# A change to a kernel

A Trainium2 kernel in raw Bass. Each change is traced through the code before it is run; then its result is given, and at the end why.

## The inputs

The reference program's inputs, by name, type and shape:

~~~text
L0_attn_x: float32 [8, 512, 128]
L0_attn_w_q: float32 [8, 8, 16]
L0_attn_w_k: float32 [8, 8, 16]
L0_attn_w_v: float32 [8, 8, 16]
L0_ffn_gate_w: float32 [128, 32]
L0_ffn_shared_gate_w: float32 [128, 256]
L0_ffn_shared_up_w: float32 [128, 256]
L0_ffn_shared_down_w: float32 [256, 128]
L0_ffn_routed_gate_w: float32 [32, 128, 256]
L0_ffn_routed_up_w: float32 [32, 128, 256]
L0_ffn_routed_down_w: float32 [32, 256, 128]
L0_c: float32 [8, 128]
L0_wmod: float32 [128, 768]
~~~

## The kernel

This version passes the check below. Parts that the changes do not touch are left out, as marked.

~~~python
from contextlib import ExitStack
import concourse.bass as bass
from concourse import mybir
F32 = mybir.dt.float32
BF16 = mybir.dt.bfloat16
I32 = mybir.dt.int32
ALU = mybir.AluOpType
ACT = mybir.ActivationFunctionType
AX = mybir.AxisListType
P = 128
D = 128
NB = 8
T = 512
TILES = T // P
HEADS = 16
HEAD_D = D // HEADS
E = 32
F = 256
FC = F // P
TOKENS = NB * T
PIECE = 32
PIECES = P // PIECE
BLOCKS = E + TOKENS // P - 1
PARTS = [0, E + 5, E + 12, BLOCKS]
BLOCKS_PER_LOAD = 8
SPARES, SPARES_FROM, SPARES_AHEAD = 5, 1, 3
RING = 24
TAILS_FROM = 8
AWAKE_BEFORE_TABLE, AWAKE_AFTER_TABLE = 6, 2
WARM_FIRST, WARM_AHEAD = 5, 2
CAP = TOKENS + P
C_BASE, C_XS, C_NUM, C_GATE = 0, D, 2 * D, 2 * D + 1
ROW = C_GATE + D
GAMMA = float(D) ** -0.5
EPS = 1e-5
FLOOR = 0.25
C_ID, C_UP, C_MASK, C_HEAD = 0, P, 2 * P, 3 * P
C_COS = 4 * P
C_SIN = C_COS + T
C_REV = C_SIN + T
C_ROW = C_REV + E
C_ALL = C_ROW + 1
class At:
    def __init__(self, k, i=None, period=4):
        self.k, self.i, self.period = k, i, period
    def __add__(self, n):
        return At(self.k + n, self.i, self.period)
    def count(self, per, extra):
        c = per * self.k + extra
        return c if self.i is None else self.i * (per * self.period) + c
    @property
    def number(self):
        return self.count(1, 0)
    def turn(self, ring, per=1, extra=0):
        c = per * (self.k // ring) + extra
        return c if self.i is None else self.i * (per * self.period // ring) + c
FIRST_STEP = -2
LAST = NB - 1
HALVED = LAST - 1
GATED = HALVED
LAYER_NORMS = {norm: n for n, norm in enumerate(
    (kind, k) for b in range(FIRST_STEP, NB + 1) for kind, k in ((0, b + 2), (1, b)) if 0 <= k < NB)}
def step_uses(b):
    return [
        ("p2", b - 1, 1), ("p3", b - 1, 2), ("s0", b - 2, 3), ("down", b - 3, 1), ("n1", b + 1, 2), ("pv", b, 1),
        ("p0", b, 0), ("q0", b + 1, 2), ("q1", b + 1, 3), ("k0", b + 1, 0), ("k1", b + 1, 1), ("s1", b - 2, 2),
        ("h2", b - 2, 3), ("p1", b, 0), ("n2", b - 1, 1), ("s2", b - 2, 2), ("s3", b - 2, 0)]
DRAIN_USES = [
    ("p2", LAST, 1), ("p3", LAST, 2), ("down", LAST - 2, 0), ("s0", LAST - 1, 3), ("h2", LAST - 1, 4), ("s1", LAST - 1, 5),
    ("s2", LAST - 1, 0), ("n2", LAST, 1), ("s3", LAST - 1, 2), ("down0", LAST - 1, 6), ("s0", LAST, 3), ("down1", LAST - 1, 5),
    ("h2", LAST, 4), ("s1", LAST, 1), ("s2", LAST, 0), ("down0", LAST, 6), ("s3", LAST, 2), ("down1", LAST, 3)]
USED_BANKS = 7
def places():
    made = [use for b in range(FIRST_STEP, NB) for use in step_uses(b) if 0 <= use[1] < NB] + DRAIN_USES
    used, place = [0] * USED_BANKS, {}
    for kind, k, bank in made:
        place[kind, k] = bank, used[bank]
        used[bank] += 1
    return place, used
PLACES, USES_OF_BANK = places()
SORT_STEPS = 3 + (E.bit_length() - 1) + 19
EXPERT_STEPS = 4
def place_of(kind, b):
    return PLACES[kind, b.k]
HALF = D // 2
PROJECTED = ("q0", "q1", "k0", "k1")
def halves(ap):
    return ap.rearrange("p (i two) -> p two i", two=2)
def block_program(nc, x, w_q, w_k, w_v, gate_w, sg_w, su_w, sd_w, rg_w, ru_w, rd_w, c, wmod, table, sel, out):
    with ExitStack() as ctx:
        def sb(name, shape, dt=F32):
            return ctx.enter_context(nc.sbuf_tensor(name, shape, dt))
        def sem(name):
            return ctx.enter_context(nc.semaphore(name))
        bank = [ctx.enter_context(nc.psum_tensor(f"bank{n}", [P, 512], F32)) for n in range(8)]
        gates = nc.dram_tensor("gates", (NB, 2 * D), F32).ap()
        sorted_rows = nc.dram_tensor("sorted_rows", ((E + 1) * CAP + P * PIECE, ROW), F32).ap()
# ... lines 98 to 100 left out
        w_v_full = sb("w_v_full", [P, D])
        w_router = sb("w_router", [P, E])
        mod_cols = sb("mod_cols", [P, 4, NB])
        ident_b = sb("ident_b", [P, P], BF16)
# ... lines 105 to 110 left out
        HALF_DOWN = E // 2 * FC * D
# ... lines 112 to 115 left out
        def carver(part):
            at = [0]
            def carve(*shape):
                n = 1
                for size in shape:
                    n *= size
                piece = part[:, at[0]:at[0] + n]
                at[0] += n
                names = "abc"[:len(shape)]
                return piece.rearrange(f"p ({' '.join(names)}) -> p {' '.join(names)}", **dict(zip(names, shape)))
            return carve
# ... lines 127 to 138 left out
        def spare_w(o, m):
            return spares[o % SPARES * (PIECES - 1) + m - 1]
# ... lines 141 to 145 left out
        normed2 = carve_late(TILES, D)
        ht2 = carve_late(2, T)
        sh_tanh = carve_late(2, T // 2)
        sh_silu = carve_late(2, T // 2)
        sh_act_t = carver(carve_late(2 * FC * T // 2))(2, FC, T // 2)
        w_qk = carve_late(2, D)
        w_sd_now = carve_late(FC * D)
        gated_sd = carver(qkt[:, 0].rearrange("p a t -> p (a t)"))(LAST + 1 - GATED, FC * D)
        last_act_t = carver(qkt[:, 1].rearrange("p a t -> p (a t)"))(2, FC * T // 2)
        stats = sb("stats", [P, 2, TILES, 6])
        mean_var = sb("mean_var", [P, NB + 1, TILES, 2])
        var_eps = sb("var_eps", [P, 2, TILES])
        rstd = sb("rstd", [P, 2, TILES])
        neg_mean = sb("neg_mean", [P, TILES])
        shift = sb("shift", [P, TILES])
        neg_max = sb("neg_max", [P, TILES])
        row_sum = sb("row_sum", [P, 2, TILES])
        row_inv = sb("row_inv", [P, TILES])
        top_logit = sb("top_logit", [P, 2, TILES])
        first = sb("first", [P, TILES])
        top_exp = sb("top_exp", [P, 2, TILES])
        half_col = sb("half_col", [P, 1])
        score = sb("score", [P, 2, TILES])
        counts = sb("counts", [P, 2, E])
        own_rank = sb("own_rank", [P, TILES, E])
        rank_own = sb("rank_own", [P, TILES])
        c_cols = sb("c_cols", [P, NB])
        c_exp = sb("c_exp", [P, NB])
        c_den = sb("c_den", [P, NB])
        c_inv = sb("c_inv", [P, NB])
        c_silu = sb("c_silu", [P, NB])
        g_over = sb("g_over", [NB, 2 * D])
        g_under = sb("g_under", [NB, 2 * D])
        g_rows = sb("g_rows", [NB, 2 * D])
        n_pad = sb("n_pad", [P, E], I32)
        n_pieces = sb("n_pieces", [P, E], I32)
        PAD = E // 2
        ends = sb("ends", [P, 2, PAD + E])
        before_me = sb("before_me", [P, E])
        blocks_before = sb("blocks_before", [P, E])
        own_before = sb("own_before", [P, 1])
# ... lines 187 to 214 left out
        w_rep = carve(3, D)
        ident = tab[:, C_ID:C_ID + P]
        cosines = tab[:, C_COS:C_SIN]
        sines = tab[:, C_SIN:C_REV]
# ... lines 219 to 239 left out
        CONSTS = 9
# ... lines 241 to 243 left out
        mod_full = sem("mod_full")
        mod_out = sem("mod_out")
        g_step = sem("g_step")
        G_STEPS = 5
        gates_kept = sem("gates_kept")
        rows_full = sem("rows_full")
        warm_made = sem("warm_made")
        rows_out_done = sem("rows_out_done")
        value_gates = sem("value_gates")
        w_made = sem("w_made")
        wv_ready = sem("wv_ready")
        stat_done = [sem("stat_done_first"), sem("stat_done_second")]
        aggr_done = [sem("aggr_done_first"), sem("aggr_done_second")]
        eps_done = sem("eps_done")
        rstd_done = sem("rstd_done")
        neg_mean_done = sem("neg_mean_done")
        shift_done = sem("shift_done")
        norm1_done = sem("norm1_done")
        norm2_done = sem("norm2_done")
        b_full = [sem(f"b_full{n}") for n in range(USED_BANKS)]
        b_out = [sem(f"b_out{n}") for n in range(USED_BANKS)]
        rot_done = sem("rot_done")
        s_full = sem("s_full")
        max_done = sem("max_done")
        exp_done = sem("exp_done")
        y_full = sem("y_full")
        inv_done = sem("inv_done")
        x2_done = sem("x2_done")
        r_full = sem("r_full")
        r_step = sem("r_step")
        top_done = sem("top_done")
# ... lines 275 to 277 left out
        rank_step = sem("rank_step")
        RANK_STEPS = 6
# ... lines 280 to 298 left out
        c_act = sem("c_act")
        c_afull = sem("c_afull")
        c_aout = sem("c_aout")
        c_dfull = sem("c_dfull")
        c_dout = sem("c_dout")
        unsorted = [sem(f"unsorted{n}") for n in range(4)]
        BANK = bank[0:USED_BANKS]
        BS = bank[4:6]
        BY = bank[6]
        BR = bank[7]
        RT = bank[0:2]
        RU = bank[2:5]
        RD = bank[5:7]
        RA = bank[7]
        logits = BR[:, 0:TILES * E].rearrange("p (j e) -> p j e", e=E)
        R0 = 256
        rank_ps = BR[:, R0:R0 + (TILES + 1) * E].rearrange("p (j e) -> p j e", e=E)
        def batches(step, between=lambda: None):
            for k in range(FIRST_STEP, NB):
                step(At(k))
                if k == -1:
                    between()
        def blocks(eng, step):
            part[:] = PARTS[0:2]
            for k in range(PARTS[0] - 3, PARTS[1] + 3):
                step(At(k))
            if eng is not nc.tensor:
                eng.wait_ge(expert_done, EXPERT_STEPS)
            used = eng.value_load(used_pieces[0:1, 0:1], min_val=0, max_val=pieces_in(BLOCKS))
            for n in range(1, len(PARTS) - 1):
                with eng.If(used > pieces_in(PARTS[n])):
                    part[:] = PARTS[n:n + 2]
                    for k in range(PARTS[n] - 3, PARTS[n + 1] + 3):
                        step(At(k))
        part = [0, 0]
        def part_start():
            return part[0]
        def part_end():
            return part[1]
        def in_part(b):
            return part[0] <= b.k < part[1]
        def in_range(b, n):
            return 0 <= b.k < n
        def overflow(b):
            return b.k - E
        def pieces_in(end):
            return PIECES * (end - E)
        def landed_rows(b):
            return sum(16 * (1 if k < E else PIECES) for k in range(b.k % RING, b.k + 1, RING))
        def row_starts(engine, rows, b, n):
            _, starts = nc.values_load_multi_w_load_instructions(
                rows[0:1, b:b + n], engines=[engine], min_val=0, max_val=(E + 1) * CAP + (P - 1) * PIECE,
                skip_runtime_bounds_check_because="DVE makes them from counts of at most TOKENS rows in E experts")
            return starts
        def down_uses(b, j):
            return f"down{j // 2}" if b.k >= HALVED else "down"
        def mean_var_of(b, n):
            return mean_var[:, NB if n else b.k]
        def layer_norm_turn(b, n):
            return LAYER_NORMS[n, b.k] + 1
        block = ctx.enter_context(nc.Block())
        def load_weight_rows(engine, m):
            for n, w in enumerate((w_q, w_k, w_v)):
                engine.dma_start(w_rep[m * HALF:(m + 1) * HALF, n],
                                 w.rearrange("q d h -> q (d h)").unsqueeze(1).broadcast_to([HEAD_D, HEADS // 2, D])
                                 ).then_inc(s_weights, 16)
        @block.sync
        def _(sp):
            sp.dma_start(c_cols[:, :], c.rearrange("b d -> d b"), allow_slow_non_contiguous=True).then_inc(s_c, 16)
            def load_x(b):
                sp.dma_start(tok[:, b, :, C_BASE:C_BASE + D], x_tok[:, b]).then_inc(s_x[b], 16)
# ... lines 370 to 384 left out
            sp.dma_start(tab[:, C_REV:], table[:, C_REV:]).then_inc(s_angles, 16)
            sp.dma_start(w_router[:, :], gate_w).then_inc(s_router, 16)
            for b in range(2, NB):
                load_x(b)
# ... lines 389 to 391 left out
            def load_up(e):
                sp.dma_start(w_gu[:, e:e + 8, 0:F], rg_w[e:e + 8].rearrange("e p n -> p e n")).then_inc(s_routed_w, 16)
                sp.dma_start(w_gu[:, e:e + 8, F:2 * F], ru_w[e:e + 8].rearrange("e p n -> p e n")).then_inc(s_routed_w, 16)
            def load_down(e):
                sp.dma_start(w_down[:, e:e + 8], rd_w[e:e + 8].rearrange("e (c p) n -> p e c n", p=P)
                             ).then_inc(s_down_w[e // 8], 16)
# ... lines 398 to 419 left out
            def room_for(b):
                if b.k >= RING:
                    o = b + -RING
                    sp.wait_ge(unsorted[o.k % 4], o.turn(4, 16, 16))
            def load_first(e):
                room_for(At(e))
                sp.dma_start(rows_in[:, e % RING], sorted_rows[(E - e) * P:(E - e + 1) * P, :]
                             ).then_inc(rows_in_s[e % RING], 16)
            def blank_tails(first, end):
                for row in row_starts(mybir.EngineType.SP, tail_row, first, end - first):
                    sp.dma_start(sorted_rows[bass.ds(row, PIECE)], sorted_rows[0:PIECE]).then_inc(tails_kept, 16)
            def load_overflow(first, end):
                sp.wait_ge(tails_kept, 16 * pieces_in(end))
                for k in range(first, end):
                    room_for(At(k))
                    for m, row in enumerate(row_starts(mybir.EngineType.SP, first_row, pieces_in(k), PIECES)):
                        sp.dma_start(rows_in[m * PIECE:(m + 1) * PIECE, k % RING], sorted_rows[bass.ds(row, PIECE), :]
                                     ).then_inc(rows_in_s[k % RING], 16)
# ... lines 438 to 445 left out
            def landed(end):
                for n in range(4):
                    sp.wait_ge(unsorted[n], 16 * len(range(n, end, 4)))
# ... lines 449 to 457 left out
        def _(pool):
# ... lines 459 to 466 left out
            def gates_joined():
                pool.wait_ge(g_step, 4)
                nc.gpsimd.tensor_tensor(g_rows[:, :], g_over[:, :], g_under[:, :], ALU.add).then_inc(g_step, 1)
            def casts():
                pool.wait_ge(s_ident, 16)
                pool.wait_ge(s_masks, 16)
                for made, column in ((ident_b, C_ID), (upper_b, C_UP), (mask_b, C_MASK)):
                    nc.gpsimd.tensor_copy(made[:, :], tab[:, column:column + P]).then_inc(consts_made, 1)
# ... lines 475 to 487 left out
            def value_weights(b):
                if b.k >= 2:
                    bk, before = place_of("pv", b + -2)
                    pool.wait_ge(b_full[bk], before + 1)
                pool.wait_ge(value_gates, b.k // (NB // 2) + 1)
                if b.k == 0:
                    pool.wait_ge(w_made, 5)
                nc.gpsimd.tensor_tensor(w_value[:, b.k % 2], w_v_full[:, :], gate_rows[:, b.k], ALU.mult
                                        ).then_inc(wv_ready, 1)
            def rotate(b, m):
                for n in (2 * m, 2 * m + 1):
                    bk, before = place_of(PROJECTED[n], b)
                    pool.wait_ge(b_out[bk], before + 1)
                if b.k >= 2:
                    pool.wait_ge(s_full, b.count(TILES, -TILES))
                nc.gpsimd.tensor_tensor(qkt[:, b.k % 2, m], rope_parts[:, 2 * m], rope_parts[:, 2 * m + 1], ALU.add
                                        ).then_inc(rot_done, 1)
            def gate_down(b, dest):
                if b.k == 0:
                    pool.wait_ge(s_shared_w, 48)
                    pool.wait_ge(rows_out_done, 16 * TILES)
                elif b.k < GATED:
                    bk, before = place_of("down", b + -1)
                    pool.wait_ge(b_full[bk], before + 1)
                nc.gpsimd.tensor_tensor(dest.rearrange("p (c n) -> p c n", c=FC), w_sd[:, :, :],
                                        tok[:, b.k, 0:1, C_GATE:C_GATE + D].broadcast_to([P, FC, D]), ALU.mult
                                        ).then_inc(sd_gated, 1)
# ... lines 515 to 555 left out
            def drain():
                last = At(LAST)
                pool.wait_ge(s_full, TILES * LAST)
                for b in range(GATED, NB):
                    gate_down(At(b), gated_sd[:, b - GATED])
                for j in range(TILES):
                    scatter(last + -3, j)
                rstd_of(last, 1)
                for b in range(LAST - 2, NB):
                    for j in range(TILES):
                        scatter(At(b), j)
# ... lines 567 to 569 left out
            def block_step(b):
                o = b + -2
                if in_part(o):
                    r = o.k % 4
                    pool.wait_ge(c_dout, o.count(1, 1))
                    nc.gpsimd.indirect_dma_start(
                        out=out_rows,
                        out_offset=bass.IndirectOffsetOnAxis(ap=rows_in[:, o.k % RING, C_NUM:C_NUM + 1].bitcast(I32), axis=0),
                        in_=rows_out[:, r], in_offset=None, bounds_check=TOKENS - 1, oob_is_err=False).then_inc(unsorted[r], 16)
            blocks(nc.gpsimd, block_step)
        @block.tensor
        def _(pe):
            def keep_warm(n):
                for _ in range(n):
                    nc.tensor.matmul(BS[1][:, 0:T // 2], normed2[:, 0], normed2[:, 0:2].rearrange("p j d -> p (j d)"), start=True, stop=True)
            pe.wait_ge(warm_made, 1)
            keep_warm(WARM_FIRST)
            pe.wait_ge(s_cond, 16)
            pe.wait_ge(c_step, 3)
            for n, part in enumerate((0, 1, 3, 4)):
                of_part = wmod_sb[:, part * D:(part + 1) * D]
                for m in range(2) if n < 2 else ():
                    nc.tensor.matmul(BR[m * HALF:(m + 1) * HALF, n * NB:(n + 1) * NB], of_part[:, m::2], c_silu[:, :],
                                     start=True, stop=True)
                if n >= 2:
                    last = nc.tensor.matmul(BR[:, n * NB:(n + 1) * NB], of_part, c_silu[:, :], start=True, stop=True)
            last.then_inc(mod_full, 1)
            def gate_columns():
                pe.wait_ge(s_cond_gates, 16)
                for n, part in enumerate((2, 5)):
                    last = nc.tensor.matmul(BY[0:NB, n * D:(n + 1) * D], c_silu[:, :], wmod_sb[:, part * D:(part + 1) * D],
                                            start=True, stop=True)
                last.then_inc(gate_full, 1)
            def bank_for(kind, b):
                bk, before = place_of(kind, b)
                if before:
                    pe.wait_ge(b_out[bk], before)
                elif bk == 6:
                    pe.wait_ge(x2_done, NB)
                elif bk >= 4:
                    pe.wait_ge(exp_done, NB * TILES)
                return BANK[bk], b_full[bk]
            def read_out(kind, b):
                bk, before = place_of(kind, b)
                pe.wait_ge(b_out[bk], before + 1)
            def normed_t(b):
                pe.wait_ge(norm1_done, b.count(1, 1))
                to, full = bank_for("n1", b)
                for j in range(TILES):
                    last = nc.tensor.transpose(to[:, j * P:(j + 1) * P], normed[:, b.k % 2, j], ident)
                last.then_inc(full, 1)
            def project(b, n):
# ... lines 622 to 627 left out
                for part in range(2):
                    cols = slice(part * T // 2, (part + 1) * T // 2)
                    for m, (to, full) in enumerate(banks):
                        rows = slice(m * HALF, (m + 1) * HALF)
                        last = nc.tensor.matmul(to[:, cols], w_qk[rows, n], ht[rows, b.k % 2, cols], start=True, stop=True)
                        if part:
                            last.then_inc(full, 1)
            def project_values(b):
                pe.wait_ge(wv_ready, b.count(1, 1))
                to, full = bank_for("pv", b)
                for j in range(TILES):
                    last = nc.tensor.matmul(to[:, j * D:(j + 1) * D], ht[:, b.k % 2, j * P:(j + 1) * P],
                                            w_value[:, b.k % 2], start=True, stop=True)
                last.then_inc(full, 1)
            def scores(b, j):
                if j == 0:
                    pe.wait_ge(rot_done, b.count(2, 2))
                if b.k > 0 or j >= 2:
                    pe.wait_ge(exp_done, b.count(TILES, j - 1))
                nc.tensor.matmul(BS[j % 2][:, 0:(j + 1) * P], qkt[:, b.k % 2, 0, j * P:(j + 1) * P],
                                 qkt[:, b.k % 2, 1, 0:(j + 1) * P], start=True, stop=True)
                nc.tensor.matmul(BS[j % 2][:, j * P:(j + 1) * P], ident_b[:, :], mask_b[:, :],
                                 start=False, stop=True, skip_group_check=True).then_inc(s_full, 1)
            def probs_turned(b, j):
                pe.wait_ge(exp_done, b.count(TILES, j + 1))
                to, full = bank_for(f"p{j}", b)
                for k in range(j + 1):
                    last = nc.tensor.transpose(to[:, k * P:(k + 1) * P], probs[:, j % 2, k * P:(k + 1) * P], ident)
                last.then_inc(full, 1)
            def values(b, j):
                read_out(f"p{j}", b)
                if j == 0:
                    bk, before = place_of("pv", b)
                    pe.wait_ge(b_out[bk], before + 1)
                if j == 0 and b.k > 0:
                    pe.wait_ge(x2_done, b.count(1, 0))
                if j == 0 and b.k == 0:
                    pe.wait_ge(value_gates, 1)
                for k in range(j + 1):
                    last = nc.tensor.matmul(BY[:, j * D:(j + 1) * D], probs_t[:, j % 2, k],
                                            values_of[:, b.k % 2, k], start=(k == 0), stop=(k == j))
                last.then_inc(y_full, 1)
            def second_t(b):
                pe.wait_ge(norm2_done, b.count(1, 1))
                to, full = bank_for("n2", b)
                for j in range(TILES):
                    last = nc.tensor.transpose(to[:, j * P:(j + 1) * P], normed2[:, j], ident)
                last.then_inc(full, 1)
            def route(b):
                if b.k == 0:
                    pe.wait_ge(s_router, 16)
                    pe.wait_ge(value_gates, 2)
                read_out("n2", b)
                if b.k > 0:
                    pe.wait_ge(rank_step, b.count(RANK_STEPS, 4 - RANK_STEPS))
                for j in range(TILES):
                    last = nc.tensor.matmul(logits[:, j], ht2[:, b.k % 2, j * P:(j + 1) * P], w_router[:, :],
                                            start=True, stop=True)
                last.then_inc(r_full, 1)
            def rows_again(b):
                to, full = bank_for("h2", b)
                for j in range(TILES):
                    last = nc.tensor.transpose(to[:, j * P:(j + 1) * P], ht2[:, b.k % 2, j * P:(j + 1) * P], ident)
                last.then_inc(full, 1)
            def rank(b):
                pe.wait_ge(onehot_done, b.count(1, 1))
                nc.tensor.matmul(rank_ps, upper_b[:, :], onehot[:, b.k], start=True, stop=True)
                for j in range(TILES):
                    last = nc.tensor.matmul(rank_ps[:, j + 1:], ones_b[:, :],
                                            onehot[:, b.k, j:j + 1].broadcast_to([P, TILES - j, E]),
                                            start=False, stop=True, skip_group_check=True)
                last.then_inc(r_full, 1)
            def shared_up(b, n):
                half, ch = n // FC, n % FC
                if b.k == 0 and n == 0:
                    pe.wait_ge(s_shared_w, 48)
                to, full = bank_for(f"s{n}", b)
                for gu in range(2):
                    last = nc.tensor.matmul(to[:, gu * T // 2:(gu + 1) * T // 2], w_sgu[:, gu, ch * P:(ch + 1) * P],
                                            ht2[:, b.k % 2, half * T // 2:(half + 1) * T // 2], start=True, stop=True)
                last.then_inc(full, 1)
            def gated_weights(b):
                return gated_sd[:, b.k - GATED] if b.k >= GATED else w_sd_now
            def shared_down(b):
                for n in range(2 * FC):
                    bk, before = place_of(f"s{n}", b)
                    pe.wait_ge(b_out[bk], before + 1)
                to, full = bank_for("down", b)
                down_of(to, b, 0, TILES, full)
            def down_of(to, b, first, end, full):
                pe.wait_ge(sd_gated, b.count(1, 1))
                w_gated = gated_weights(b)
                for j in range(first, end):
                    for ch in range(FC):
                        half = last_act_t[:, j // 2].rearrange("p (c t) -> p c t", c=FC) if b.k == LAST else sh_act_t[:, j // 2]
                        last = nc.tensor.matmul(to[:, j * D:(j + 1) * D], half[:, ch, (j % 2) * P:(j % 2 + 1) * P],
                                                w_gated[:, ch * D:(ch + 1) * D], start=(ch == 0), stop=(ch == FC - 1))
                last.then_inc(full, 1)
            def half_down(b, half):
                for ch in range(FC):
                    bk, before = place_of(f"s{half * FC + ch}", b)
                    pe.wait_ge(b_out[bk], before + 1)
                to, full = bank_for(f"down{half}", b)
                down_of(to, b, half * TILES // 2, (half + 1) * TILES // 2, full)
            def stay_awake(n):
                pe.wait_ge(x2_done, NB)
                for _ in range(n):
                    nc.tensor.matmul(BY[:, :], ident, cosines, start=True, stop=True)
            def table_rows():
                pe.wait_ge(sort_step, SORT_STEPS)
                nc.tensor.matmul(BR[0:1, 0:P], expert_col[:, :], ident, start=True, stop=True)
                nc.tensor.matmul(BR[0:1, P:2 * P], row_col[:, :], ident, start=True, stop=True)
                nc.tensor.matmul(BR[0:1, 2 * P:3 * P], tail_col[:, :], ident, start=True, stop=True).then_inc(expert_full, 1)
            def step(b):
                if in_range(b + -1, NB):
                    values(b + -1, 1)
                    probs_turned(b + -1, 2)
                if in_range(b + -2, NB):
                    route(b + -2)
                if in_range(b + -1, NB):
                    probs_turned(b + -1, 3)
                if in_range(b, NB):
                    scores(b, 0)
                if in_range(b + -1, NB):
                    values(b + -1, 2)
                    values(b + -1, 3)
                if in_range(b, NB):
                    scores(b, 1)
                if in_range(b + -2, NB):
                    shared_up(b + -2, 0)
                if in_range(b + -3, NB):
                    shared_down(b + -3)
                if in_range(b + -2, NB):
                    rank(b + -2)
                if in_range(b + 1, NB):
                    normed_t(b + 1)
                if in_range(b, NB):
                    scores(b, 2)
                    project_values(b)
# ... lines 767 to 784 left out
            def value_rows():
                pe.wait_ge(g_step, G_STEPS)
                pe.wait_ge(s_sel, 16)
                pe.wait_ge(mod_out, 2)
                for n, to in enumerate((BY, BR)):
                    for m in range(NB // 2):
                        last = nc.tensor.matmul(to[:, m * D:(m + 1) * D], sel_sb[:, n * NB // 2 + m], g_rows[:, 0:D],
                                                start=True, stop=True)
                    last.then_inc(rows_full, 1)
                keep_warm(WARM_AHEAD)
            def masks_made():
                value_rows()
                pe.wait_ge(consts_made, CONSTS)
            def drain():
                last = At(LAST)
                values(last, 1)
                probs_turned(last, 2)
                route(last + -1)
                probs_turned(last, 3)
                values(last, 2)
                values(last, 3)
                rank(last + -1)
                shared_down(last + -2)
                shared_up(last + -1, 0)
                rows_again(last + -1)
                shared_up(last + -1, 1)
                shared_up(last + -1, 2)
                second_t(last)
                shared_up(last + -1, 3)
                half_down(last + -1, 0)
                route(last)
                shared_up(last, 0)
                half_down(last + -1, 1)
                rows_again(last)
                shared_up(last, 1)
# ... lines 820 to 834 left out
            def rows_turned(b):
                pe.wait_ge(rows_in_s[b.k % RING], landed_rows(b))
                if b.k >= 2:
                    pe.wait_ge(c_tout, b.count(1, -1))
                nc.tensor.transpose(RT[b.k % 2][:, 0:P], rows_in[:, b.k % RING, C_XS:C_XS + D], ident).then_inc(c_tfull, 1)
            at = {}
            def experts_of(k):
                first, end = pieces_in(k), pieces_in(min(k + BLOCKS_PER_LOAD, part_end()))
                _, values = nc.values_load_multi_w_load_instructions(
                    expert_row[0:1, first:end:PIECES], engines=[mybir.EngineType.PE], min_val=0, max_val=(E - 1) * FC * D,
                    skip_runtime_bounds_check_because="DVE counts at most E experts and takes the minimum with E - 1")
                at.update(zip(range(first, end, PIECES), values))
            def pieces_of(b, col, width):
                expert = at[PIECES * overflow(b)]
                start = col if col < 2 * F else col - 2 * F
                first = (w_gu_flat[:, bass.ds(expert * (2 * F // (FC * D)) + start, width)] if col < 2 * F
                         else w_down_flat[:, bass.ds(expert + start, width)])
                others = [spare_w(overflow(b), m)[:, col:col + width] for m in range(1, PIECES)]
                for m, w in enumerate((first, *others)):
                    yield slice(m * PIECE, (m + 1) * PIECE), w
            def expert_up(b):
# ... lines 856 to 859 left out
                if b.k < E:
                    for n in range(2 * FC):
                        last = nc.tensor.matmul(to[:, n * P:(n + 1) * P], w_gu[:, b.k, n * P:(n + 1) * P], rows_t[:, b.k % 2],
                                                start=True, stop=True)
                    last.then_inc(c_gfull, 1)
                else:
                    pe.wait_ge(spare_made, 2 * (PIECES - 1) * (overflow(b) + 1))
                    for part_of in range(2):
                        for rows, w in pieces_of(b, part_of * F, F):
                            last = nc.tensor.matmul(to[rows, part_of * F:(part_of + 1) * F], rows_t[:, b.k % 2, rows], w,
                                                    start=True, stop=True)
                    last.then_inc(c_gfull, 1)
            def act_turned(b):
                o = overflow(b)
                pe.wait_ge(c_act, b.count(1, 1))
                if o >= 1:
                    pe.wait_ge(c_aout, o)
                for ch in range(FC):
                    last = nc.tensor.transpose(RA[:, ch * P:(ch + 1) * P],
                                               r_act[:, b.k % 2, ch * P:(ch + 1) * P], ident)
                last.then_inc(c_afull, 1)
            def expert_down(b):
# ... lines 882 to 913 left out
        def _(act):
# ... lines 915 to 917 left out
            def gates_out():
                normalise_first(At(1))
                act.wait_ge(g_step, G_STEPS)
                act.dma_start(gates, g_rows[:, :]).then_inc(gates_kept, 16)
                for n, frm in enumerate((BY, BR)):
                    act.wait_ge(rows_full, n + 1)
                    nc.scalar.copy(gate_rows[:, n * NB // 2:(n + 1) * NB // 2], frm[:, :].rearrange("p (b d) -> p b d", d=D)
                                   ).then_inc(value_gates, 1)
            def full(kind, b):
                bk, before = place_of(kind, b)
                act.wait_ge(b_full[bk], before + 1)
                return BANK[bk], b_out[bk]
            def modulated_out(b, kind, dest, n):
                frm, done = full(kind, b)
                nc.scalar.activation(dest[:, b.k % 2], frm[:, :], ACT.Identity,
                                     bias=mod_cols[:, n, b.k:b.k + 1],
                                     scale=mod_cols[:, n + 1, b.k:b.k + 1]).then_inc(done, 1)
            def exponentials(b, j):
                act.wait_ge(max_done, b.count(TILES, j + 1))
                kind, of = (f"p{j - 2}", b) if j >= 2 else (f"p{j + 2}", b + -1)
                if of.k >= 0:
                    bk, before = place_of(kind, of)
                    act.wait_ge(b_full[bk], before + 1)
                nc.scalar.activation(probs[:, j % 2, 0:(j + 1) * P], BS[j % 2][:, 0:(j + 1) * P], ACT.Exp,
                                     bias=neg_max[:, j:j + 1], scale=1.0,
                                     accum_out=row_sum[:, b.k % 2, j:j + 1]).then_inc(exp_done, 1)
            def values_out(b):
                bk, before = place_of("pv", b)
                act.wait_ge(b_full[bk], before + 1)
                if b.k >= 2:
                    act.wait_ge(y_full, b.count(TILES, -TILES))
                nc.scalar.copy(values_of[:, b.k % 2].rearrange("p j d -> p (j d)"), BANK[bk][:, :]
                               ).then_inc(b_out[bk], 1)
            def probs_out(b, j):
                frm, done = full(f"p{j}", b)
                if b.count(TILES, j - 1) > 0:
                    act.wait_ge(y_full, b.count(TILES, j - 1))
                nc.scalar.copy(probs_t[:, j % 2, 0:j + 1], frm[:, 0:(j + 1) * P].rearrange("p (k t) -> p k t", t=P)
                               ).then_inc(done, 1)
            def second_out(b):
                if b.k >= 2:
                    bk, before = place_of("s3", b + -2)
                    act.wait_ge(b_full[bk], before + 1)
                    act.wait_ge(r_full, b.count(2, -3))
                    bk, before = place_of("h2", b + -2)
                    act.wait_ge(b_full[bk], before + 1)
                modulated_out(b, "n2", ht2, 2)
            def normalise_first(b):
                act.wait_ge(shift_done, b.k)
                if b.k >= 2:
                    bk, before = place_of("n1", b + -2)
                    act.wait_ge(b_full[bk], before + 1)
                for j in range(TILES):
                    last = nc.scalar.activation(normed[:, b.k % 2, j].rearrange("p (two i) -> p i two", two=2),
                                                tok[:, b.k, j, C_BASE:C_BASE + D].rearrange("p (i two) -> p i two", two=2),
                                                ACT.Identity, bias=shift[:, j:j + 1], scale=rstd[:, 0, j:j + 1])
                last.then_inc(norm1_done, 1)
            def first_out(b):
                if b.k >= 2:
                    for kind in ("k1", "pv"):
                        bk, before = place_of(kind, b + -2)
                        act.wait_ge(b_full[bk], before + 1)
                modulated_out(b, "n1", ht, 0)
            def score_of(b):
                act.wait_ge(top_done, b.count(1, 1))
                if b.k == 0:
                    act.wait_ge(consts_made, CONSTS)
                nc.scalar.activation(top_exp[:, b.k % 2], top_logit[:, b.k % 2], ACT.Tanh, scale=0.5).then_inc(sig_tanh, 1)
                act.wait_ge(sig_tanh, b.count(1, 1))
                nc.scalar.activation(score[:, b.k % 2], top_exp[:, b.k % 2], ACT.Identity, bias=half_col[:, :], scale=0.5
                                     ).then_inc(score_done, 1)
            def scaled_out(b):
                frm, done = full("h2", b)
                act.wait_ge(score_done, b.count(1, 1))
                for j in range(TILES):
                    last = nc.scalar.activation(tok[:, b.k, j, C_XS:C_XS + D], frm[:, j * P:(j + 1) * P], ACT.Copy,
                                                scale=score[:, b.k % 2, j:j + 1])
                last.then_inc(done, 1)
            def shared_tanh(b, n):
                bk, before = place_of(f"s{n}", b)
                act.wait_ge(b_full[bk], before + 1)
                if b.k > 0 or n >= 2:
                    of, out_before = place_of(f"s{(n + 2) % 4}", b if n >= 2 else b + -1)
                    act.wait_ge(b_out[of], out_before + 1)
                if b.k == LAST:
                    nc.scalar.activation(sh_silu[:, n % 2], BANK[bk][:, 0:T // 2], ACT.Silu).then_inc(tanh_done, 1)
                    return
                nc.scalar.activation(sh_tanh[:, n % 2], BANK[bk][:, 0:T // 2], ACT.Tanh, scale=0.5).then_inc(tanh_done, 1)
            def step(b):
                if in_range(b + -1, NB):
                    exponentials(b + -1, 2)
                if in_range(b + -3, NB):
                    scaled_out(b + -3)
                if in_range(b + -1, NB):
                    probs_out(b + -1, 1)
                if in_range(b + -2, NB):
                    second_out(b + -2)
                if in_range(b + -3, NB):
                    shared_tanh(b + -3, 2)
                    shared_tanh(b + -3, 3)
                if in_range(b + -1, NB):
                    exponentials(b + -1, 3)
                    probs_out(b + -1, 2)
                    probs_out(b + -1, 3)
                if in_range(b, NB):
                    exponentials(b, 0)
                if b.k > 0 and in_range(b + 1, NB):
                    normalise_first(b + 1)
                if in_range(b + -2, NB):
                    shared_tanh(b + -2, 0)
                if in_range(b + 1, NB):
                    first_out(b + 1)
                if in_range(b, NB):
                    values_out(b)
                    probs_out(b, 0)
                    exponentials(b, 1)
                if in_range(b + -2, NB):
                    shared_tanh(b + -2, 1)
                    score_of(b + -2)
            def drain():
                last = At(LAST)
                exponentials(last, 2)
                scaled_out(last + -2)
                probs_out(last, 1)
                second_out(last + -1)
                shared_tanh(last + -2, 2)
                shared_tanh(last + -2, 3)
                exponentials(last, 3)
                probs_out(last, 2)
                probs_out(last, 3)
                shared_tanh(last + -1, 0)
                score_of(last + -1)
                shared_tanh(last + -1, 1)
                shared_tanh(last + -1, 2)
                second_out(last)
                shared_tanh(last + -1, 3)
                scaled_out(last + -1)
                score_of(last)
                nc.scalar.activation(c_exp[:, :], c_cols[:, :], ACT.Silu)
                shared_tanh(last, 0)
                shared_tanh(last, 1)
                scaled_out(last)
                shared_tanh(last, 2)
                shared_tanh(last, 3)
            act.wait_ge(mod_out, 2)
# ... lines 1063 to 1065 left out
            def experts_of_pieces(o):
                if o == 0:
                    act.wait_ge(expert_done, EXPERT_STEPS)
                    act.wait_ge(s_routed_w, 16 * 2 * E // 8)
                    for landed in s_down_w:
                        act.wait_ge(landed, 16)
                _, experts = nc.values_load_multi_w_load_instructions(
                    expert_row[0:1, PIECES * o + 1:PIECES * (o + 1)], engines=[mybir.EngineType.Activation],
                    min_val=0, max_val=(E - 1) * FC * D,
                    skip_runtime_bounds_check_because="DVE counts at most E experts and takes the minimum with E - 1")
                at.update(((o, m + 1), value) for m, value in enumerate(experts))
            def copy_up(o, m):
                nc.scalar.copy(spare_w(o, m)[:, 0:2 * F], w_gu_flat[:, bass.ds(at[o, m] * (2 * F // (FC * D)), 2 * F)]
                               ).then_inc(spare_made, 1)
            def copy_down(o, m):
                nc.scalar.copy(spare_w(o, m)[:, 2 * F:], w_down_flat[:, bass.ds(at[o, m], FC * D)]).then_inc(spare_made, 1)
            def copies(b):
                if b.k < E:
# ... lines 1084 to 1095 left out
            def copies_for(o):
                if SPARES <= o < overflow(At(part[1])):
                    experts_of_pieces(o)
                    act.wait_ge(c_dfull, E + o - SPARES + 1)
                    for m in range(1, PIECES):
                        copy_up(o, m)
                        copy_down(o, m)
            def block_step(b):
# ... lines 1104 to 1107 left out
                if in_part(n):
                    act.wait_ge(c_tfull, n.count(1, 1))
                    if n.k >= 2:
                        act.wait_ge(c_gfull, n.count(1, -1))
                    nc.scalar.copy(rows_t[:, n.k % 2], RT[n.k % 2][:, 0:P]).then_inc(c_tout, 1)
                if in_part(b):
                    act.wait_ge(c_gfull, b.count(1, 1))
# ... lines 1115 to 1119 left out
                if in_part(o) and o.k >= E:
                    act.wait_ge(c_afull, overflow(o) + 1)
                    act.wait_ge(c_dfull, o.count(1, -2))
                    nc.scalar.copy(r_act_t[:, o.k % 3], RA[:, 0:F].rearrange("p (c t) -> p c t", c=FC)).then_inc(c_aout, 1)
            blocks(nc.scalar, block_step)
        @block.vector
        def _(dve):
            V = nc.vector
# ... lines 1128 to 1156 left out
            dve.wait_ge(mod_full, 1)
            cols = BR[:, 0:4 * NB].rearrange("p (a two b) -> p a two b", two=2, b=NB)
            kept = mod_cols[:, :, :].rearrange("p (a two) b -> p a two b", two=2)
            V.tensor_copy(kept[:, :, 0], cols[:, :, 0]).then_inc(mod_out, 1)
            V.tensor_scalar(kept[:, :, 1], cols[:, :, 1], 1.0, None, ALU.add).then_inc(mod_out, 1)
            def weights_made():
                dve.wait_ge(s_weights, 16 * 6)
                dve.wait_ge(s_head, 16)
                head = tab[:, C_HEAD:C_HEAD + D]
                for n, scale in ((0, GAMMA), (1, 1.0)):
                    for m in range(2):
                        rows = slice(m * HALF, (m + 1) * HALF)
                        V.scalar_tensor_tensor(out=w_qk[rows, n].rearrange("p (twice i) -> p twice i", twice=2),
                                               in0=halves(w_rep[rows, n])[:, m:m + 1].broadcast_to([HALF, 2, HALF]), scalar=scale,
                                               in1=halves(head[rows])[:, m:m + 1].broadcast_to([HALF, 2, HALF]),
                                               op0=ALU.mult, op1=ALU.mult).then_inc(w_made, 1)
                V.tensor_tensor(w_v_full[:, :], w_rep[:, 2], head, ALU.mult).then_inc(w_made, 1)
            def gates_made():
                dve.wait_ge(gate_full, 1)
                g = BY[0:NB, 0:2 * D]
                V.tensor_scalar(g_over[:, :], g, FLOOR, None, ALU.max).then_inc(g_step, 1)
                V.tensor_scalar(g_under[:, :], g, -FLOOR, None, ALU.min).then_inc(g_step, 1)
                dve.wait_ge(g_step, 1)
                V.scalar_tensor_tensor(out=g_over[:, :], in0=g, scalar=0.0, in1=g_over[:, :], op0=ALU.is_ge, op1=ALU.mult
                                       ).then_inc(g_step, 1)
                dve.wait_ge(g_step, 2)
                V.scalar_tensor_tensor(out=g_under[:, :], in0=g, scalar=0.0, in1=g_under[:, :], op0=ALU.is_lt, op1=ALU.mult
                                       ).then_inc(g_step, 1)
            def weights_and_gates():
                statistics(At(1), 0)
                weights_made()
                gates_made()
# ... lines 1189 to 1203 left out
            def rope_part(b, n):
                if b.k == 0 and n == 0:
                    dve.wait_ge(s_angles, 16 * 4)
                bk, before = place_of(PROJECTED[n], b)
                dve.wait_ge(b_full[bk], before + 1)
                if b.k > 0:
                    dve.wait_ge(rot_done, b.count(2, n // 2 - 1))
                V.tensor_tensor(rope_parts[:, n], BANK[bk][:, :], sines if n % 2 else cosines, ALU.mult
                                ).then_inc(b_out[bk], 1)
            def row_max(b, j):
                dve.wait_ge(s_full, b.count(TILES, j + 1))
                if b.k > 0:
                    dve.wait_ge(exp_done, b.count(TILES, j + 1 - TILES))
                V.tensor_reduce(neg_max[:, j:j + 1], BS[j % 2][:, 0:(j + 1) * P], AX.X, ALU.max, negate=True
                                ).then_inc(max_done, 1)
            def attention_out(b):
                dve.wait_ge(y_full, b.count(TILES, TILES))
                V.reciprocal(row_inv[:, :], row_sum[:, b.k % 2]).then_inc(inv_done, 1)
                dve.wait_ge(inv_done, b.count(1, 1))
                for j in range(TILES):
                    last = V.scalar_tensor_tensor(out=tok[:, b.k, j, C_BASE:C_BASE + D], in0=BY[:, j * D:(j + 1) * D],
                                                  scalar=row_inv[:, j:j + 1], in1=tok[:, b.k, j, C_BASE:C_BASE + D],
                                                  op0=ALU.mult, op1=ALU.add)
                last.then_inc(x2_done, 1)
            def choose(b):
                dve.wait_ge(r_full, b.count(2, 1))
                V.tensor_reduce(top_logit[:, b.k % 2], logits, AX.X, ALU.max).then_inc(top_done, 1)
                dve.wait_ge(top_done, b.count(1, 1))
                V.tensor_tensor(logits, logits, top_logit[:, b.k % 2].unsqueeze(2).broadcast_to([P, TILES, E]),
# ... lines 1233 to 1236 left out
                dve.wait_ge(r_step, b.count(3, 2))
                V.tensor_reduce(first[:, :], logits, AX.X, ALU.max).then_inc(r_step, 1)
                dve.wait_ge(r_step, b.count(3, 3))
                V.tensor_tensor(onehot[:, b.k, 0:TILES], logits, first[:, :].unsqueeze(2).broadcast_to([P, TILES, E]),
                                ALU.is_equal).then_inc(onehot_done, 1)
            def ranks_out(b):
                dve.wait_ge(r_full, b.count(2, 2))
                V.tensor_tensor(rank_ps, rank_ps, counts[:, (b.k + 1) % 2].unsqueeze(1).broadcast_to([P, TILES + 1, E]),
                                ALU.add).then_inc(rank_step, 1)
# ... lines 1246 to 1274 left out
            def gated_out(b, kind, first, end):
                bk, before = place_of(kind, b)
                dve.wait_ge(b_full[bk], before + 1)
                base = tok[:, b.k, first:end, C_BASE:C_BASE + D]
                shared = BANK[bk][:, first * D:end * D].rearrange("p (j d) -> p j d", d=D)
                V.tensor_tensor(base, base, shared, ALU.add).then_inc(b_out[bk], 1)
# ... lines 1281 to 1320 left out
            def chained(ins):
                steps[0] += 1
                ins.then_inc(sort_step, 1)
                dve.wait_ge(sort_step, steps[0])
# ... lines 1325 to 1362 left out
            def tables_out():
                dve.wait_ge(expert_full, 1)
                V.tensor_scalar(expert_row[:, :], BR[0:1, 0:P], float(E - 1), float(FC * D), ALU.min, ALU.mult
                                ).then_inc(expert_done, 1)
                V.tensor_copy(first_row[:, :], BR[0:1, P:2 * P]).then_inc(expert_done, 1)
                V.tensor_copy(tail_row[:, :], BR[0:1, 2 * P:3 * P]).then_inc(expert_done, 1)
            def drain():
                last = At(LAST)
# ... lines 1371 to 1425 left out
_INS = ["L0_attn_x", "L0_attn_w_q", "L0_attn_w_k", "L0_attn_w_v", "L0_ffn_gate_w", "L0_ffn_shared_gate_w",
# ... lines 1427 to 1448 left out
def kernel(**inputs):
# ... lines 1450 to 1456 left out
    for name, a in [(n, _np.ascontiguousarray(inputs[n])) for n in _INS] + [("table", table), ("sel", sel)]:
        arrays[f"in_{name}"] = a
        args.append(nc.dram_tensor(f"in_{name}", a.shape, _mybir.dt.from_np(a.dtype), kind="ExternalInput").ap())
    args.append(nc.dram_tensor("out_0", (NB, T, D), F32, kind="ExternalOutput").ap())
# ... lines 1461 to 1464 left out
~~~

## The check

Each version is built for the chip and then run in the instruction-level simulator with its race detector on. The run must end, and the outputs must be finite and agree with the reference within bounds. A version can fail by a data race, a semaphore race, a deadlock, NaN or inf, wrong values, a read of memory that it has not written, or a refusal by the build. The simulator fills memory that was never written with NaN and refuses most reads of bytes that still belong to an earlier tile.

## Change 1, to the kernel above

~~~diff
--- before.py
+++ after.py
@@ -168,6 +168,7 @@
         score = sb("score", [P, 2, TILES])
         counts = sb("counts", [P, 2, E])
         own_rank = sb("own_rank", [P, TILES, E])
+        logits_t = sb("logits_t", [P, P])
         rank_own = sb("rank_own", [P, TILES])
         c_cols = sb("c_cols", [P, NB])
         c_exp = sb("c_exp", [P, NB])
@@ -256,6 +257,8 @@
         aggr_done = [sem("aggr_done_first"), sem("aggr_done_second")]
         eps_done = sem("eps_done")
         rstd_done = sem("rstd_done")
+        e_full = sem("e_full")
+        e_out = sem("e_out")
         neg_mean_done = sem("neg_mean_done")
         shift_done = sem("shift_done")
         norm1_done = sem("norm1_done")
@@ -311,6 +314,7 @@
         RD = bank[5:7]
         RA = bank[7]
         logits = BR[:, 0:TILES * E].rearrange("p (j e) -> p j e", e=E)
+        by_expert = BR[:, TILES * E:TILES * E + P]
         R0 = 256
         rank_ps = BR[:, R0:R0 + (TILES + 1) * E].rearrange("p (j e) -> p j e", e=E)
         def batches(step, between=lambda: None):
@@ -680,10 +684,21 @@
                 read_out("n2", b)
                 if b.k > 0:
                     pe.wait_ge(rank_step, b.count(RANK_STEPS, 4 - RANK_STEPS))
+                if b.k == LAST:
+                    for j in range(TILES):
+                        last = nc.tensor.matmul(logits[:, j], ht2[:, b.k % 2, j * P:(j + 1) * P], w_router[:, :],
+                                                start=True, stop=True)
+                    last.then_inc(r_full, 1)
+                    return
+                if b.k > 0:
+                    pe.wait_ge(e_out, b.k)
                 for j in range(TILES):
-                    last = nc.tensor.matmul(logits[:, j], ht2[:, b.k % 2, j * P:(j + 1) * P], w_router[:, :],
+                    last = nc.tensor.matmul(by_expert[j * E:(j + 1) * E], w_router[:, :], ht2[:, b.k % 2, j * P:(j + 1) * P],
                                             start=True, stop=True)
-                last.then_inc(r_full, 1)
+                last.then_inc(e_full, 1)
+            def logits_turned(b):
+                pe.wait_ge(e_out, b.k + 1)
+                nc.tensor.transpose(BR[:, 0:TILES * E], logits_t[:, :], ident).then_inc(r_full, 1)
             def rows_again(b):
                 to, full = bank_for("h2", b)
                 for j in range(TILES):
@@ -748,6 +763,8 @@
                     probs_turned(b + -1, 3)
                 if in_range(b, NB):
                     scores(b, 0)
+                if in_range(b + -2, NB):
+                    logits_turned(b + -2)
                 if in_range(b + -1, NB):
                     values(b + -1, 2)
                     values(b + -1, 3)
@@ -801,6 +818,7 @@
                 probs_turned(last, 2)
                 route(last + -1)
                 probs_turned(last, 3)
+                logits_turned(last + -1)
                 values(last, 2)
                 values(last, 3)
                 rank(last + -1)
@@ -972,6 +990,11 @@
                                                 tok[:, b.k, j, C_BASE:C_BASE + D].rearrange("p (i two) -> p i two", two=2),
                                                 ACT.Identity, bias=shift[:, j:j + 1], scale=rstd[:, 0, j:j + 1])
                 last.then_inc(norm1_done, 1)
+            def logits_out(b):
+                act.wait_ge(e_full, b.k + 1)
+                if b.k > 0:
+                    act.wait_ge(r_full, b.count(2, -1))
+                nc.scalar.copy(logits_t[:, :], by_expert).then_inc(e_out, 1)
             def first_out(b):
                 if b.k >= 2:
                     for kind in ("k1", "pv"):
@@ -1018,6 +1041,9 @@
                 if in_range(b + -1, NB):
                     exponentials(b + -1, 3)
                     probs_out(b + -1, 2)
+                if in_range(b + -2, NB):
+                    logits_out(b + -2)
+                if in_range(b + -1, NB):
                     probs_out(b + -1, 3)
                 if in_range(b, NB):
                     exponentials(b, 0)
@@ -1044,6 +1070,7 @@
                 shared_tanh(last + -2, 3)
                 exponentials(last, 3)
                 probs_out(last, 2)
+                logits_out(last + -1)
                 probs_out(last, 3)
                 shared_tanh(last + -1, 0)
                 score_of(last + -1)
~~~

### Trace

1. The hunks in order.
- SBUF: `logits_t`, [128,128] F32, 512 bytes per partition.
- Semaphores `e_full` and `e_out`.
- View `by_expert = BR[:, TILES * E:TILES * E + P]`, bank 7 columns 128 to 255.
- `route`: LAST keeps the old matmuls. Other batches wait on `e_out`, write `by_expert` in four 32-partition pieces and raise `e_full`.
- `logits_turned`: waits `e_out`, transposes `logits_t` into bank 7 columns 0 to 127 and raises `r_full`.
- PE `step`: `logits_turned(b-2)` after `scores(b,0)`. PE drain: `logits_turned(last-1)` after `probs_turned(last,3)`.
- ACT: `logits_out` copies `by_expert` to `logits_t`. It is called between `probs_out(...,2)` and `probs_out(...,3)`, in step and drain.

2. Shapes and meaning. For j=0..3 the output is `by_expert[32j:32j+32]`, [32,128]. The stationary operand `w_router[:, :]` is [128,32] and the moving one is [128,128]. The product is w_router.T @ ht2, experts by tokens. Row 32j+e, column t holds the logit of token t of tile j for expert e. The transpose gives token t, column 32j+e, which is `rearrange("p (j e) -> p j e", e=E)` of `BR[:, 0:TILES * E]`. Every logit arrives where `choose` reads it.

3. Are the operands legal? Output partitions start at 0, 32, 64, 96, each with M=32. The Trainium skill's TensorE page allows column tiles at exactly those starts, and each output of 128 fp32 stays in one bank. ACT copies PSUM to SBUF in F32, [128,128]. The transpose reads F32 SBUF with the F32 `ident` and writes 128 F32 columns. All are legal.

4. Do the accumulation bits survive? Each `start=True` piece clears bank 7's bits in its own quadrant, and nothing there is accumulating. `rank(b-1)` finished earlier in PE order, and `rank(b)` comes later in the same step. The transpose also precedes `rank(b)`. That group begins with `start=True` over rank_ps columns 256 to 415, and no new write falls inside it. The partial sums are safe.

5. First trip, k=0. PE step 2 calls `route(0)`. `pe.wait_ge(value_gates, 2)` shows that ACT has read bank 7 after `value_rows`. Four matmuls end in e_full=1. ACT `logits_out(0)` waits `e_full` 1, copies, and sets e_out=1. `logits_turned(0)` waits 1 and sets r_full=1. `choose(0)` waits `b.count(2, 1)`=1. `rank(0)` sets 2, and `ranks_out(0)` waits 2.

6. Middle trip, k=3. `route(3)` waits rank_step 3*6-2=16 and e_out 3, the latter set by `logits_out(2)`. It sets e_full=4. `logits_out(3)` waits e_full 4 and r_full 5. r_full 5 is 2*2+1, the transpose of batch 2, so `logits_t` is free. It sets e_out=4. `logits_turned(3)` waits 4 and sets r_full=7, which is what `choose(3)` wants.

7. Last trips. k=6 sits in the drain: `route(last + -1)` waits e_out 6 and sets e_full=7. ACT `logits_out(last + -1)` waits e_full 7 and r_full 11 and sets e_out=7. `logits_turned(last + -1)` waits 7 and sets r_full=13. k=7 takes the early return, writes logits directly and sets r_full=15. Neither side waits for an eighth `e_full` or `e_out`. Each semaphore has one raising engine and a fixed order, so no wait can be met by a wrong increment.

8. Can bank 7 collide? The Trainium skill's PSUM page makes any two engines on one bank and quadrant a collision, even at disjoint columns. ACT reads `by_expert` from `e_full` to `e_out`. PE's next bank 7 write is `logits_turned`, behind `pe.wait_ge(e_out, b.k + 1)`. Between them PE issues `probs_turned(b-1,3)` into bank 2 and `scores(b,0)` into bank 4. DVE's `choose(b)` waits for the transpose and `ranks_out(b)` waits for `rank(b)`. DVE's work on batch b-1 is behind `route(b)`'s wait on rank step 4. The later steps are in left-out lines of `ranks_out`; if they touched bank 7 they would already meet PE's logits writes in `route`. No printed overlap remains.

9. Does the changed meaning of `r_full` break another waiter? `second_out(b)` waits `b.count(2, -3)`, so 1 for b=2, now raised by `logits_turned(0)`. It follows `route(0)` on PE, and the TensorE page states that matmuls complete in program order. So the read of `ht2` is still finished before the overwrite. The other ht2 readers keep their own waits.

10. Could ACT and PE wait on each other? In PE step b the order is `probs_turned(b-1,2)`, `route(b-2)`, `probs_turned(b-1,3)`, `scores(b,0)`, `logits_turned(b-2)`. ACT before `logits_out(b-2)` ends with `exponentials(b-1,3)` and `probs_out(b-1,2)`. The latter needs p2's transpose, before `route`, and y_full 4(b-1)+1, from `values(b-1,0)`, before this step's `values(b-1,1)`. PE's `probs_turned(b-1,3)` wants exp_done 4b, raised by ACT before `logits_out`. `scores(b,0)` wants exp_done 4b-1, also earlier. `second_out(b-2)` precedes `logits_out`, and `route` needs it through `read_out("n2", b)`. Nothing ACT does first needs `logits_turned(b-2)`.

11. Could DVE close a cycle? `choose(b-2)` now finishes its wait only after `exponentials(b-1,3)`, hence after `row_max(b-1,3)`. PE's `probs_turned(b-1,3)` also needs bank 2 released by s2 of batch b-3, and `scores(b,0)` needs both rotations of batch b, fed by `rope_part`. If DVE issued `choose(b-2)` ahead of any of those, the kernel would hang. DVE's step, its shared_act and its drain order are left out, so this cannot be decided. Partial evidence: the projections of batch b and s2 of b-3 belong to step b-1 in `step_uses`, as does the score of `row_max(b-1,3)` by the one-step lag on ACT. That fits DVE handling them before `choose(b-2)`.

12. Does `attention_out(b-1)` matter? It waits for `values(b-1,3)`, issued after `logits_turned(b-2)`. `logits_turned` needs only ACT, whose preceding work does not wait on this batch's `x2_done`. Either order against `choose` is harmless.

13. Later bank 7 users. `table_rows` writes columns 0 to 383 after PE has passed e_out 7. The routed stage's RA is bank 7, and its transposes are on the same PE queue, also after e_out 7. ACT's last `by_expert` read is ordered before both.

14. Neighbours and first writers. `logits_t` is written whole by the copy before each transpose. `by_expert` is written in all 128 partitions and 128 columns before each copy. On ACT, `probs_out` on either side uses other buffers. Growth is 512 bytes; the total cannot be formed because the large carved tensors are left out. Two more semaphores against the 256 on the core, of which some are reserved, is no visible problem.

15. The values: the dot product runs over the same 128 features with operands exchanged, and the transpose through `ident` changes no value. No printed line gives a wrong route.

16. Weighing. The riskiest new access is ACT's read of bank 7 beside PE and DVE. It is closed by `pe.wait_ge(e_out, b.k + 1)` on one side and by the `rank_step` wait with `choose`'s `r_full` wait on the other. What remains is a possible hang through DVE's unseen order, and an unseen space total. Nothing printed fails, so a pass is forecast.

Verdict before the run: it passes the check (chance of passing: 77 in 100).

### Result

The version passed the check. It also gave the right result on a Trainium2 chip.

## Why change 1 passed

A near version failed with a data race:

~~~text
PsumBankConflict: PSUM bank conflict (core 0): PE WRITE(bank7) and the earlier DVE READ(bank7) both use PSUM bank 7, partitions 0-31, and nothing orders them: the earlier instruction is DVE instruction #148 and engine PE is only synchronized with DVE instructions through #144.
Prior Instruction I-8338 : DVE TensorTensor out=[dt.float32@own_rank_set:[[128, 128], [1, 128]]] in=[dt.float32@bank7_set+256:[[512, 128], [1, 128]], dt.bfloat16@onehot_set:[[1280, 128], [1, 128]]] op=AluOpType.mult  update:S[rank_step]++1
[cut]
~~~

From that version to this one:

~~~diff
--- before.py
+++ after.py
@@ -683,6 +683,7 @@
                     pe.wait_ge(value_gates, 2)
                 read_out("n2", b)
+                if b.k > 0:
+                    pe.wait_ge(rank_step, b.count(RANK_STEPS, 4 - RANK_STEPS))
                 if b.k == LAST:
-                    logits_free(b)
                     for j in range(TILES):
                         last = nc.tensor.matmul(logits[:, j], ht2[:, b.k % 2, j * P:(j + 1) * P], w_router[:, :],
@@ -696,10 +697,6 @@
                                             start=True, stop=True)
                 last.then_inc(e_full, 1)
-            def logits_free(b):
-                if b.k > 0:
-                    pe.wait_ge(rank_step, b.count(RANK_STEPS, 4 - RANK_STEPS))
             def logits_turned(b):
                 pe.wait_ge(e_out, b.k + 1)
-                logits_free(b)
                 nc.tensor.transpose(BR[:, 0:TILES * E], logits_t[:, :], ident).then_inc(r_full, 1)
             def rows_again(b):
~~~

The new early write is the weakest place. `route` now fills `by_expert`, bank 7 columns 128 to 255, while `ranks_out` of the previous batch may still be reading `rank_ps` in the same bank. Disjoint columns give no protection: the message counts bank and partitions, and the Trainium skill's PSUM page makes the collision one of bank and quadrant.

The line that keeps it right is `pe.wait_ge(rank_step, b.count(RANK_STEPS, 4 - RANK_STEPS))`, placed in `route` before either branch. For b=3 it asks for 16, step 4 of batch 2.

The near version puts that wait in `logits_free`, which a non-last batch calls only in `logits_turned`, after the `by_expert` matmuls have been issued. Its message shows DVE reading `bank7_set+256` into `own_rank_set` and raising `rank_step`, against a PE write on partitions 0-31. PE was synchronized through DVE #144, while the read was #148. The PE instruction is not named. It is likely the first `by_expert[j * E:(j + 1) * E]` matmul, since j=0 covers those partitions and is issued before the wait, while the transpose stands behind `logits_free`.

After that wait, `e_full`, `e_out` and `r_full` pass the bank from PE to ACT, back to PE, then to DVE.

The trace in hindsight. The forecast was right. Step 8 decided it: it set DVE's work on the previous batch behind `route`'s wait on `rank_step`, and step 16 named that wait again. Recounted, batch 3 waits for `rank_step` 16, `e_out` 3 and `r_full` 5, as step 6 says. 

Step 11 rested on the left-out DVE order, and the pass settles that no cycle closes there. Step 14's unformed space total is settled too, since the build took the kernel. Step 8's remark on the later rank steps rested on left-out lines of `ranks_out`; the race detector reported nothing there. The near version's conflict was reported by the simulator; its effect on a chip is not run.

To carry over. When a change adds an earlier write to a PSUM bank that another engine still reads at other columns, check that the wait for that reader stands before the first new write, and not only before the later write to the old columns.
